# A change to a kernel

A Trainium2 kernel in raw Bass. Each change is traced through the code before it is run; then its result is given, and at the end why.

## The inputs

From the reference program:

~~~python
kernel_name = 'mk_decoder_postln_d4_seqx_r4_11e1e7'
~~~

The reference program's inputs, by name, type and shape:

~~~text
x: float32 [2, 1024, 256]
ctx_1024: float32 [2, 77, 256]
mask_S2_ik0: int32 [77]
mask_BxS2_bf0: bool [2, 77]
mask_Bx1xSxS2_ik1: int32 [2, 1, 1024, 77]
L0_attn_w_i: float32 [256]
L0_attn_w_f: float32 [256]
L0_attn_w_h: float32 [256]
L0_xattn_qkv_w: float32 [768, 256]
L0_xattn_proj_w: float32 [256, 256]
L0_xattn_proj_b: float32 [256]
L0_ffn_W_exp: float32 [256, 1024]
L0_ffn_b_exp: float32 [1024]
L0_ffn_up_weights: float32 [10, 512, 2, 2]
L0_ffn_up_bias: float32 [1024]
L0_ffn_down_weights: float32 [10, 512, 2, 2]
L0_ffn_W_con: float32 [1024, 256]
L0_ffn_b_con: float32 [256]
L0_ffn_down_bias: float32 [256]
L1_attn_Wq: float32 [256, 256]
L1_attn_bq: float32 [256]
L1_attn_Wk: float32 [256, 256]
L1_attn_bk: float32 [256]
L1_attn_Wv: float32 [256, 256]
L1_attn_bv: float32 [256]
L1_attn_Wo: float32 [256, 256]
L1_attn_bo: float32 [256]
L1_xattn_Wq: float32 [256, 256]
L1_xattn_Wk: float32 [256, 256]
L1_xattn_Wv: float32 [256, 256]
L1_xattn_Wo: float32 [256, 256]
L1_ffn_Wr: float32 [256, 8]
L1_ffn_Wg: float32 [8, 256, 512]
L1_ffn_Wu: float32 [8, 256, 512]
L1_ffn_Wd: float32 [8, 512, 256]
L1_ffn_Sg: float32 [256, 512]
L1_ffn_Su: float32 [256, 512]
L1_ffn_Sd: float32 [512, 256]
L2_attn_Wq: float32 [16, 16]
L2_attn_Wk: float32 [16, 16]
L2_attn_Wv: float32 [16, 16]
L2_attn_W_out: float32 [256, 256]
L2_attn_b_out: float32 [256]
L2_xattn_Wq: float32 [256, 64]
L2_xattn_bq: float32 [64]
L2_xattn_Wk: float32 [256, 64]
L2_xattn_bk: float32 [64]
L2_ffn_gate_W: float32 [256, 8]
L2_ffn_W1: float32 [8, 256, 128]
L2_ffn_b1: float32 [8, 128]
L2_ffn_W2: float32 [8, 128, 256]
L2_ffn_b2: float32 [8, 256]
L2_ffn_Ws1: float32 [256, 128]
L2_ffn_bs1: float32 [128]
L2_ffn_Ws2: float32 [128, 256]
L2_ffn_bs2: float32 [256]
L2_ffn_route_scale: float32 []
L3_attn_Wq: float32 [256, 256]
L3_attn_Wk: float32 [256, 256]
L3_attn_Wv: float32 [256, 256]
L3_attn_Wo: float32 [256, 256]
L3_xattn_Wq: float32 [256, 256]
L3_xattn_Wk: float32 [256, 256]
L3_xattn_Wv: float32 [256, 256]
L3_xattn_Wo: float32 [256, 256]
L3_ffn_router_w: float32 [256, 16]
L3_ffn_router_b: float32 [16]
L3_ffn_w1: float32 [16, 256, 512]
L3_ffn_b1: float32 [16, 512]
L3_ffn_w2: float32 [16, 512, 256]
L3_ffn_b2: float32 [16, 256]
~~~

## The kernel

This version passes the check below. Parts that the changes do not touch are left out, as marked.

~~~python
from contextlib import ExitStack
import concourse.bass as bass
from concourse import mybir
F32 = mybir.dt.float32
F32R = mybir.dt.float32r
BF16 = mybir.dt.bfloat16
I32 = mybir.dt.int32
U8 = mybir.dt.uint8
U32 = mybir.dt.uint32
ALU = mybir.AluOpType
ACT = mybir.ActivationFunctionType
AX = mybir.AxisListType
P = 128
D = 256
KT = D // P
NB = 2
S = 1024
T = NB * S
NT = T // P
CH = 512
NCH = T // CH
M = 77
# ... lines 23 to 39 left out
def named(**items):
    return type("Named", (), items)
def sems(nc, names):
    return named(**{n: nc.alloc_semaphore(f"{n}_{tag()}") for n in names.split()})
def sbuf(nc, st, name, shape, dt=F32):
    return st.enter_context(nc.sbuf_tensor(f"{name}_{tag()}", shape, dt))
def sbuf_right(nc, st, name, shape, dt=F32):
    return st.enter_context(nc.sbuf_tensor(f"{name}_{tag()}", shape, dt, side="right"))
def psum(nc, st, name, shape, dt=F32):
    return st.enter_context(nc.psum_tensor(f"{name}_{tag()}", shape, dt))
# ... lines 50 to 53 left out
def constants(nc, env, st, dram):
# ... lines 55 to 59 left out
    def load_x(sp, i):
        k, b = i // NB, i % NB
        sp.dma_start(env.xT[:, k, b * S:(b + 1) * S], dram.xT[k * P:(k + 1) * P, b * S:(b + 1) * S]).then_inc(x_in[i], 16)
# ... lines 63 to 70 left out
    def run(pool):
# ... lines 72 to 110 left out
    return named(load_x=load_x, load_pads=load_pads, pads=pads, run=run, minus=minus, x_in=x_in,
                 ident_shaped=s.ident_shaped, minus_shaped=s.minus_shaped)
def attention_front(nc, env, st, dram, w_count, folded=False):
# ... lines 114 to 116 left out
    first = sbuf_right(nc, st, "first", [P, 2, 2, S], F32R)
# ... lines 118 to 121 left out
    loaded = [n for n in ("bq", "bk") if n in dram]
# ... lines 123 to 125 left out
    def load(sp):
        for i, n in enumerate(("bq", "bk")):
            if n in dram:
                sp.dma_start(bias[:, i, :], dram[n]).then_inc(s.bias_ready, 16)
        if bv is not None:
            sp.dma_start(bv[:, :], dram["bv"].partition_broadcast(P)).then_inc(s.bv_loaded, 16)
# ... lines 132 to 136 left out
    def fold(pe, bank):
# ... lines 138 to 160 left out
    def keep(act, bank, i, stored):
# ... lines 162 to 199 left out
def plain_front(nc, env, st, w_count):
    dense = sbuf_right(nc, st, "dense", [P, 2, S])
    first = sbuf_right(nc, st, "first", [P, 2, S])
# ... lines 203 to 206 left out
    def load(sp):
        pass
# ... lines 209 to 222 left out
    def keep(act, bank, i, stored):
# ... lines 224 to 245 left out
    return named(dense=dense, first=first, s=s, load=staticmethod(load), clear=staticmethod(clear), project=staticmethod(project),
                 keep=staticmethod(keep), lower=None, copy=staticmethod(copy), copy_keys=staticmethod(copy_keys),
                 copy_queries=staticmethod(copy_queries), await_copies=staticmethod(await_copies))
def row_norm(nc, env, products, rows=None, kept=True, ahead=None, masks=None, route=None, front=None):
# ... lines 250 to 254 left out
    with ExitStack() as st:
# ... lines 256 to 267 left out
        if masks:
            ahead, make = masks(st)
# ... lines 270 to 383 left out
        def _(act):
# ... lines 385 to 397 left out
            for q in range(NT // 2):
# ... lines 399 to 403 left out
                if front and q in (3, 4, 5, 7):
                    front.keep(act, front_ps[:, :], (3, 4, 5, 7).index(q), s.stored)
            store(NT - 2)
            store(NT - 1)
def turned(env, y):
    def products(pe, t, out, kept):
        for k in range(KT):
            mm = pe.matmul(out[:, k * P:(k + 1) * P], y(k, t), env.ident[:, :], start=(k == 0), stop=kept,
                           skip_group_check=True)
        return mm
    return products
# ... lines 415 to 426 stand in the diff
    seeds = sbuf(nc, st, "seeds", [P, 2, SUB])
    spots = sbuf(nc, st, "spots", [P, 2, P // SUB])
    spread = sbuf(nc, st, "spread", [P, len(FOLDS), NB8, P])
    up_rows = sbuf(nc, st, "up_rows", [P, NB8, D + 1])
    down_rows = sbuf(nc, st, "down_rows", [P, NB8, D])
# ... lines 432 to 442 stand in the diff
    def steps_done(i):
        return 4 * (i + 1) + i // STEPS + 1
    def load(sp):
        def up_coefs(first, n):
            for i in range(first, first + n):
                if i >= RU:
                    sp.wait_ge(s.u_step, steps_done(i - RU))
                sp.dma_start(coef_u[:, i % RU], dram["coef"][i]).then_inc(u_ready[i % RU], 16)
        def down_coefs(first, n):
            for i in range(first, first + n):
                if i >= RD:
                    sp.wait_ge(s.d_step, steps_done(i - RD))
                sp.dma_start(coef_d[:, i % RD], dram["coef"][2 * STEPS + i]).then_inc(d_ready[i % RD], 16)
        begin.load_x(sp, 0)
        down_coefs(0, 1)
        up_coefs(0, 1)
        begin.load_x(sp, 1)
        down_coefs(1, 1)
# ... lines 461 to 479 stand in the diff
        sp.dma_start(down_rows[:, :, :], dram["fold_down"].rearrange("(f n) d -> n f d", n=P)).then_inc(s.down_back, 16)
        sp.wait_ge(s.up_kept, 2)
        sp.dma_start(dram["fold_up"].rearrange("(f n) d -> n f d", n=P), up_rows[:, :, :]).then_inc(s.up_stored, 16)
# ... lines 483 to 496 stand in the diff
        by_high = env.ident[:, :].rearrange("p (c i) -> p c i", i=P // SUB)
        dve.tensor_reduce(seeds[:, 0, :], by_low.rearrange("p a j -> p j a"), AX.X, ALU.add).then_inc(s.marked, 1)
        dve.tensor_reduce(spots[:, 0, :], by_low, AX.X, ALU.add).then_inc(s.marked, 1)
        dve.tensor_reduce(seeds[:, 1, :], by_high, AX.X, ALU.add).then_inc(s.marked, 1)
        dve.tensor_reduce(spots[:, 1, :], by_high.rearrange("p c i -> p i c"), AX.X, ALU.add).then_inc(s.marked, 1)
        dve.wait_ge(s.marked, 4)
    def chain(eng, n):
        high, down = n in (1, 2), n // 2
        y, tmp = small[:, down], part[:, down]
        step, done = (s.d_step, s.down_spread) if down else (s.u_step, s.up_spread)
        eng.tensor_copy(y, over(seeds[:, int(high), :], NB8)).then_inc(step, 1)
        for t in range(STEPS):
            i = n % 2 * STEPS + t
            stride = 2 ** (STEPS - 1 - t if down else t)
            now = coef_d[:, i % RD] if down else coef_u[:, i % RU]
# ... lines 512 to 514 left out
            if down:
                eng.wait_ge(d_ready[i % RD], 16 * (i // RD + 1))
            else:
                eng.wait_ge(u_ready[i % RU], 16 * (i // RU + 1))
            eng.wait_ge(step, steps_done(i) - 4)
            for x in range(2):
                eng.tensor_tensor(pairs(tmp, x), pairs(y, 1 - x), pairs(par, x), ALU.mult).then_inc(step, 1)
            eng.wait_ge(step, steps_done(i) - 2)
            eng.tensor_tensor(y, y, own, ALU.mult).then_inc(step, 1)
# ... lines 524 to 537 left out
    def run(pool):
# ... lines 539 to 544 left out
    def products(pe):
# ... lines 546 to 551 left out
        pe.wait_ge(s.up_spread, 1)
        for f in range(NB8):
            mm = pe.matmul(B[:, f, :], spread[:, 0, f, :], up_rows[:, f, 0:D], start=True, stop=True)
        mm.then_inc(s.first_up, 1)
# ... lines 556 to 559 left out
        pe.wait_ge(s.down_spread, 2)
        pe.wait_ge(s.down_back, 16)
        pe.wait_ge(s.up_kept, 2)
        for f in range(NB8):
            mm = pe.matmul(A[:, f, :], spread[:, 3, f, :], down_rows[:, f, :], start=(f % 2 == 0), stop=True, skip_group_check=True)
        mm.then_inc(s.second_down, 1)
        pe.wait_ge(s.up_spread, 2)
# ... lines 567 to 572 left out
        pe.wait_ge(begin.minus_shaped, 1)
        pe.wait_ge(s.con_high, 1)
        for f in range(NB8):
            mm = pe.matmul(A[:, f, :], begin.minus[:, :], fold.con_hi[:, f, :].bitcast(F32), start=False, stop=True, skip_group_check=True)
        mm.then_inc(s.con_left, 1)
        pe.wait_ge(s.con_low, 1)
# ... lines 579 to 589 stand in the diff
    def keep_first_up(act):
        act.wait_ge(s.first_up, 1)
        act.wait_ge(s.first_bias, 1)
        act.activation(up_rows[:, :, 0:D], B[:, :, :], ACT.Copy).then_inc(s.up_kept, 1)
        act.activation(up_rows[:, :, D], A[:, 0, 0:NB8], ACT.Copy).then_inc(s.up_kept, 1)
    def keep_down_high(act):
        act.wait_ge(s.second_down, 1)
        act.activation(fold.con_hi[:, :, :], A[:, :, :], ACT.Copy).then_inc(s.con_high, 1)
    def keep_down_low(act):
        act.wait_ge(s.con_left, 1)
        act.activation(fold.con_lo[:, :, :], A[:, :, :], ACT.Copy).then_inc(s.con_low, 1)
    def keep_up_high(act):
        act.wait_ge(s.second_up, 1)
        act.activation(high_w, up_w, ACT.Copy).then_inc(s.w_high, 1)
    def keep_up_low(act):
        act.wait_ge(s.w_left, 1)
        act.activation(low_w, up_w, ACT.Copy).then_inc(s.w_low, 1)
# ... lines 607 to 615 stand in the diff
        h_out = sbuf(nc, st, "h_out", [P, KT, T])
        s = sems(nc, "loaded negated abs_done exp_done ln_done relu_done soft_done diff_done gates_done half_done sig_done "
                         "top_done v_done scanned")
        with ExitStack() as inner:
            mag = sbuf(nc, inner, "mag", [P, 2, 2, S])
            relu = sbuf(nc, inner, "relu", [P, 2, 2, S])
            diff = h_out[:, :, :].rearrange("p k (b s) -> p (k b) s", b=NB)
            gate = sbuf(nc, inner, "gate", [P, 2, 2, S])
# ... lines 624 to 630 stand in the diff
            def _(sp):
                for n in "fih":
                    sp.dma_start(w[n][:, :], dram["w_" + n]).then_inc(s.loaded, 16)
                beside.load(sp)
            @block.gpsimd
            def _(pool):
                begin.run(pool)
                beside.run(pool)
            @block.tensor
            def _(pe):
                beside.products(pe)
            @block.scalar
            def _(act):
                def sides(n):
# ... lines 645 to 647 left out
                    act.wait_ge(begin.x_in[n], 16)
                    if n >= 2:
                        act.wait_ge(s.diff_done, n - 1)
                    for a, g in enumerate("fi"):
                        act.activation(mag[:, z, a, :], x, ACT.Abs, scale=w[g][:, k:k + 1]).then_inc(s.abs_done, 1)
                    for a, g in enumerate("fi"):
                        act.activation(relu[:, z, a, :], x, ACT.Relu, scale=neg[g][:, k:k + 1]).then_inc(s.relu_done, 1)
# ... lines 655 to 660 left out
                def gates(n):
# ... lines 662 to 665 left out
                    act.activation(low[:, z, :], env.xT[:, k, b * S:(b + 1) * S], ACT.Sigmoid, scale=w["h"][:, k:k + 1]).then_inc(s.sig_done, 1)
# ... lines 667 to 670 left out
                    act.activation(gate[:, z, 0, :], diff[:, n, :], ACT.Sigmoid, scale=-1.0).then_inc(s.gates_done, 1)
                act.wait_ge(s.loaded, 48)
# ... lines 673 to 679 left out
                beside.first_down(act)
                sides(2)
                beside.first_up(act)
# ... lines 683 to 688 left out
                beside.down_high(act)
                gates(1)
                beside.down_low(act)
# ... lines 692 to 699 stand in the diff
                dve.wait_ge(s.loaded, 48)
                for g in "fi":
                    dve.tensor_scalar(neg[g][:, :], w[g][:, :], -1.0, None, ALU.mult).then_inc(s.negated, 1)
# ... lines 703 to 709 left out
                def hidden(n):
                    k, b = items[n]
                    dve.wait_ge(begin.x_in[n], 16)
                    dve.tensor_scalar(hid[:, n % 2, :], env.xT[:, k, b * S:(b + 1) * S], w["h"][:, k:k + 1], 0.5, ALU.mult, ALU.add)\
                       .then_inc(s.half_done, 1)
                def scan(n):
# ... lines 716 to 722 left out
                    dve.tensor_tensor(hid[:, z, :], hid[:, z, :], gate[:, z, 1, :], ALU.mult).then_inc(s.v_done, 1)
                    dve.wait_ge(s.v_done, n + 1)
                    dve.wait_ge(s.gates_done, 2 * n + 2)
                    dve.tensor_tensor_scan(h_out[:, k, b * S:(b + 1) * S], gate[:, z, 0, :], hid[:, z, :], 0.0,
                                           ALU.mult, ALU.add).then_inc(s.scanned, 1)
                beside.chain(dve, 2)
                hidden(0)
# ... lines 730 to 737 stand in the diff
                    if n >= 2:
# ... lines 739 to 760 stand in the diff
        inv = sbuf(nc, st, "inv", [P, UNITS, QT])
        pr = sbuf(nc, st, "pr", [P, UNITS, QT, M])
# ... lines 763 to 771 stand in the diff
            block = inner.enter_context(nc.Block())
# ... lines 773 to 783 stand in the diff
            @block.tensor
            def _(pe):
                def scores(u):
                    if u >= 2:
                        pe.wait_ge(s.sub_done, u - 1)
                    b = u * QT // HT
                    for t in range(QT):
                        tok = (u * QT + t) * P
                        for k in range(KT):
                            mm = pe.matmul(score_ps[:, u % 2, t, 0:M], env.xT[:, k, tok:tok + P], qkT[:, k, b * M:(b + 1) * M],
                                           start=(k == 0), stop=(k == KT - 1), skip_group_check=True)
                    mm.then_inc(s.score_ready, 1)
                def turn(u):
                    pe.wait_ge(s.exp_done, u + 1)
                    if u >= 2:
                        pe.wait_ge(s.turned_kept, u - 1)
                    for t in range(QT):
                        mm = pe.transpose(turn_ps[0:M, u % 2, t, :], pr[:, u, t, :], env.ident[:, :])
# ... lines 802 to 808 stand in the diff
                        if n >= 2 and i % 2 == 0:
                            pe.wait_ge(s.out_kept, 2 * (n - 1))
# ... lines 811 to 836 stand in the diff
                        scores(u + 2)
                    if u + 1 < UNITS:
                        turn(u + 1)
                    outputs(u)
            @block.scalar
            def _(act):
                def exponent(u):
                    act.wait_ge(s.sub_done, u + 1)
                    act.activation(pr[:, u], sc[:, u % 2], ACT.Exp, scale=scale).then_inc(s.exp_done, 1)
                def keep_outputs(u):
                    act.wait_ge(s.inv_done, u + 1)
                    for t in range(QT):
# ... lines 849 to 851 left out
                        act.activation(o[:, i, :], out_ps[:, n % 2, i % 2, :], ACT.Copy, scale=inv[:, u, t:t + 1]).then_inc(s.out_kept, 1)
# ... lines 853 to 859 left out
            def _(dve):
                def soften(u):
                    dve.wait_ge(s.score_ready, u + 1)
                    dve.tensor_reduce(rowmax[:, u, :], score_ps[:, u % 2, :, 0:M], AX.X, ALU.max).then_inc(s.max_done, 1)
                    dve.wait_ge(s.max_done, u + 1)
                    if u >= 2:
                        dve.wait_ge(s.exp_done, u - 1)
                    dve.tensor_tensor(sc[:, u % 2], score_ps[:, u % 2, :, 0:M], last(rowmax[:, u, :], M), ALU.subtract)                       .then_inc(s.sub_done, 1)
                def weigh(u):
                    dve.wait_ge(s.exp_done, u + 1)
                    dve.tensor_reduce(rowsum[:, u, :], pr[:, u], AX.X, ALU.add).then_inc(s.sum_done, 1)
                    dve.wait_ge(s.sum_done, u + 1)
                    dve.reciprocal(inv[:, u, :], rowsum[:, u, :]).then_inc(s.inv_done, 1)
# ... lines 873 to 890 stand in the diff
                        soften(u + 2)
                    if u + 1 < UNITS:
                        weigh(u + 1)
# ... lines 894 to 897 left out
        def proj(pe, t, out, kept):
# ... lines 899 to 903 left out
        row_norm(nc, env, proj, rows=rows, kept=False)
def butterfly_ffn(nc, env, dram, fold, ahead, front):
    NF = FF // P
    with ExitStack() as st:
        x_hi, x_lo = (room[:, :, :, :].rearrange("p a b s -> p (a b s)").rearrange("p (k t) -> p k t", k=KT) for room in (front.parts, front.first))
# ... lines 909 to 1014 left out
def stacked_attention(nc, env, dram, kind, scale, w_count, front, ahead=None):
# ... lines 1016 to 1031 left out
    wq, wk, wv = env.w3[:, 0], env.w3[:, 1], env.w3[:, 2]
# ... lines 1033 to 1085 left out
    with ExitStack() as st:
# ... lines 1087 to 1089 left out
        with ExitStack() as inner:
# ... lines 1091 to 1250 left out
            def _(pe):
# ... lines 1252 to 1287 left out
                def group(step, p, c):
                    pack = steps[step % nS] if step is not None else []
                    chunk = chunks[c % nC] if c is not None else []
                    if pack:
                        g = step // nS
                        if step:
                            pe.wait_ge(s.exp_done, 2 * (step - 1) + p + 1)
                        if p == 0 and opens[step % nS]:
                            pe.wait_ge(c_loaded[half_of[step % nS]], 32 * (g + 1))
                    if chunk:
                        gm = c // nC
                        if p == 0 and c in (0, TH):
                            front.await_copies(pe, c // TH)
                        elif p == 0 and c % nC == 0:
                            pe.wait_ge(*stacks_done(gm))
                        t, k0, k1, _ = chunk[0]
                    for side in range(2 if pack else 0):
                        j, lo, hi, _ = pack[0]
                        rows = slice(64 * side, 64 * (side + 1))
                        mm = pe.matmul(st_ps[:, p, side, 0:hi - lo], stack_of(1, g)[rows, p, j * P:(j + 1) * P], stack_of(0, g)[rows, p, lo:hi],
                                       start=True, stop=True, skip_group_check=True)
                        if side:
                            mm.then_inc(s.s_ready, 1)
                    for side in range(2 if chunk else 0):
                        key = ("piece", c, 2 * (1 - p) + side)
                        room(key)
                        rows = slice(64 * side, 64 * side + HP)
                        pe.matmul(spot(key)[:, 0:k1 - k0], stack_of(0, gm)[rows, 1 - p, t * P:(t + 1) * P],
                                  stack_of(1, gm)[rows, 1 - p, k0:k1], start=True, stop=True, skip_group_check=True).then_inc(s.dve_filled, 1)
# ... lines 1317 to 1378 left out
            def _(act):
                def keep(what, k, x):
# ... lines 1381 to 1400 left out
                def keep_values(k, x):
                    key = ("values", k, x)
                    act.wait_ge(s.act_filled, filled(key))
                    if k >= 2:
                        act.wait_ge(s.av_done, 2 * nS * (k - 1))
                    act.activation(v[:, k % 2, 2 * x:2 * x + 2, :, 0:HD], spot(key)[:, 0:D].rearrange("p (i h d) -> p i h d", i=2, h=H // 2),
                                   ACT.Copy).then_inc(s.act_freed, 1)
# ... lines 1408 to 1436 left out
            def _(dve):
                def pieces(c, heads):
                    g, i = divmod(c, nC)
                    for a in heads:
# ... lines 1441 to 1445 left out
                        if kind == "causal" and k1 == (t + 1) * P:
                            dve.tensor_tensor_reduce(out=masked[:, a, 0:k1 - k0], in0=spot(key)[:, 0:k1 - k0], in1=env.causal_wide[:, CH - (k1 - k0):],
                                                     scale=1.0, scalar=-3e38, op0=ALU.add, op1=ALU.max,
# ... lines 1449 to 1452 left out
                def keep_values(k, x):
                    key = ("values", k, x)
                    m = units[2 * k][1] // 2
                    dve.wait_ge(s.dve_filled, filled(key))
                    if k >= 2:
                        dve.wait_ge(s.av_done, 2 * nS * (k - 1))
                    dve.tensor_tensor(v[:, k % 2, 2 * x:2 * x + 2, :, 0:HD], spot(key)[:, 0:D].rearrange("p (i h d) -> p i h d", i=2, h=H // 2),
                                      over(bv[:, m * P:(m + 1) * P], 2).rearrange("p i (h d) -> p i h d", h=H // 2), ALU.add)\
                       .then_inc(s.dve_freed, 1)
# ... lines 1462 to 1479 left out
                def turned(step):
                    hc = step // nS * HALVES + half_of[step % nS]
                    dve.wait_ge(s.av_done, step + 1)
                    if hc:
                        dve.wait_ge(s.divided, hc)
                    dve.transpose(byq[:, :], acc[:, :]).then_inc(s.turned, 1)
                    dve.wait_ge(s.turned, hc + 1)
                    dve.reciprocal(inv[:, :], byq[:, :].rearrange("p (n r) -> p n r", r=2 * HD)[:, :, HD]).then_inc(s.inverted, 1)
# ... lines 1488 to 1517 left out
        row_norm(nc, env, project, ahead=ahead)
def self_attention(nc, env, dram, kind, scale, w_count, front, ahead=None, masks=None):
# ... lines 1520 to 1532 left out
    wq, wk, wv = env.w3[:, 0], env.w3[:, 1], env.w3[:, 2]
# ... lines 1534 to 1584 left out
    with ExitStack() as st:
# ... lines 1586 to 1588 left out
        with ExitStack() as inner:
# ... lines 1590 to 1693 left out
            def _(pe):
# ... lines 1695 to 1716 left out
                def group(step, p, c):
# ... lines 1718 to 1820 left out
            def _(act):
                def keep(what, k, x):
# ... lines 1823 to 1833 left out
                def keep_values(b, x):
                    key = ("values", b, x)
                    act.wait_ge(s.act_filled, filled(key))
                    act.activation(v[:, b, x, :, 0:HD], spot(key)[:, 0:D].rearrange("p (h d) -> p h d", h=H), ACT.Copy)\
                       .then_inc(s.act_freed, 1)
# ... lines 1839 to 1861 left out
            def _(dve):
# ... lines 1863 to 1900 left out
                def keep_values(b, x):
                    key = ("values", b, x)
                    dve.wait_ge(s.dve_filled, filled(key))
                    dve.tensor_tensor(v[:, b, x, :, 0:HD], spot(key)[:, 0:D].rearrange("p (h d) -> p h d", h=H),
                                      bv[:, :].rearrange("p (h d) -> p h d", h=H), ALU.add).then_inc(s.dve_freed, 1)
# ... lines 1906 to 1923 left out
                def turned(step):
                    hc = step // nS * HALVES + half_of[step % nS]
                    dve.wait_ge(s.av_done, step + 1)
                    if hc:
                        dve.wait_ge(s.divided, hc)
                    dve.transpose(byq[:, :], acc[:, :]).then_inc(s.turned, 1)
                    dve.wait_ge(s.turned, hc + 1)
                    dve.reciprocal(inv[:, :], byq[:, :].rearrange("p (n r) -> p n r", r=2 * HD)[:, :, HD]).then_inc(s.inverted, 1)
# ... lines 1932 to 1960 left out
        row_norm(nc, env, project, ahead=ahead, masks=masks)
def cross_attention(nc, env, dram, kind, hd, scale, weights, w_count, mask=None, ahead=None, route=None, split=None, early=None):
    G = HD // hd
# ... lines 1964 to 1973 left out
    WQ = NX // 2 * DR
    W = NX * P
    flat = weights
    wq = flat[:, 0:KT * WQ].rearrange("p (k n) -> p k n", k=KT)
    wk = flat[:, KT * WQ:KT * (WQ + W)].rearrange("p (k n) -> p k n", k=KT)
# ... lines 1979 to 1985 left out
    with ExitStack() as st:
        wo = sbuf(nc, st, "wo", [P, KT, D]) if G == 1 else None
        o = sbuf(nc, st, "o", [P, KT, T])
        with ExitStack() as inner:
# ... lines 1990 to 2047 left out
            def _(pe):
                def keys(u):
                    for k in range(KT):
                        mm = pe.matmul(st_ps[:, u, 0:NB * M], wk[:, k, u * P:(u + 1) * P], env.ctxT[:, k, :],
                                       start=(k == 0), stop=(k == KT - 1))
                    mm.then_inc(s.k_ready, 1)
                def values():
                    for b in range(NB):
                        for k in range(KT):
                            rows = env.ctxT[:, k, b * M:(b + 1) * M]
                            if G == 1:
                                mm = pe.matmul(max_ps[0:M, 0, b * D:(b + 1) * D], rows, wv[:, k, :], start=(b == 0 and k == 0),
                                               stop=(k == KT - 1), skip_group_check=True)
                            else:
                                mm = pe.matmul(max_ps[0:M, 0, b * D + k * P:b * D + (k + 1) * P], rows, env.ident[:, :],
                                               start=(b == 0 and k == 0), stop=True, skip_group_check=True)
                    mm.then_inc(s.v_ready, 1)
# ... lines 2065 to 2160 left out
            def _(act):
                def keep(n, h):
# ... lines 2163 to 2170 left out
                def keys(u):
                    act.wait_ge(s.k_ready, u + 1)
                    act.activation(kT[:, u].rearrange("p b m -> p (b m)"), st_ps[:, u, 0:NB * M], ACT.Identity, bias=bk[:, u:u + 1])\
                       .then_inc(s.k_kept, 1)
# ... lines 2175 to 2200 left out
            def _(dve):
# ... lines 2202 to 2212 left out
                def evacuate(g, h, gg):
                    b, u = units[g]
                    n = (g * HALVES + h) * G + gg
                    half, group = (gg, u) if G == 2 else (u % 2, u // 2)
# ... lines 2217 to 2265 left out
def expert_split(nc, st, dram, NG, per, F):
# ... lines 2267 to 2269 left out
    def opened(inner):
        raw = sbuf(nc, inner, "raw", [P, NG, NWE])
        s = sems(nc, "loaded0 loaded1 loaded2 hi_done lo_done")
        loaded = (s.loaded0, s.loaded1, s.loaded2)
        def load(sp):
            for e in range(NG):
                up = raw[:, e, 0:KT * per * F].rearrange("p (k f) -> p k f", k=KT)
                sp.dma_start(up, dram["W1"][e].rearrange("(k p) f -> p k f", p=P)).then_inc(loaded[e], 16)
                down = raw[:, e, KT * per * F:].rearrange("p (f n) -> p f n", n=D)
                sp.dma_start(down, dram["W2"][e].rearrange("(f p) n -> p f n", p=P)).then_inc(loaded[e], 16)
        def keep(act, e):
# ... lines 2281 to 2285 left out
        return named(load=staticmethod(load), keep=staticmethod(keep), lower=staticmethod(lower))
    return named(hi=hi, lo=lo, NG=NG, per=per, F=F, opened=staticmethod(opened))
def dense_moe(nc, env, dram, E, topk, split, ahead, opening):
# ... lines 2289 to 2294 left out
    with ExitStack() as st:
        y = sbuf(nc, st, "y", [P, KT, T])
        y_bias = sbuf(nc, st, "y_bias", [P, KT])
        with ExitStack() as inner:
# ... lines 2299 to 2337 left out
            def _(sp):
# ... lines 2339 to 2347 left out
                for q in range(TURNS // HV):
                    c, e = divmod(q, NG)
                    first = 0 if q else 1
# ... lines 2351 to 2404 left out
            def _(act):
                def keep(j):
# ... lines 2407 to 2486 left out
def routed_moe(nc, env, dram, E, K, F, glu, shared, out=None, ahead=None, front=None, early=None):
# ... lines 2488 to 2502 left out
    RU = 8 if glu else 6
# ... lines 2504 to 2511 left out
    with ExitStack() as st:
# ... lines 2513 to 2529 left out
        begin = sbuf(nc, st, "begin", [P, E])
# ... lines 2531 to 2578 left out
        A = psum(nc, st, "A", [P, 4, CH])
# ... lines 2580 to 2607 left out
        def down_rows(j):
# ... lines 2609 to 2817 left out
        def _(act_e):
# ... lines 2819 to 2832 left out
            def keep(u):
# ... lines 2834 to 2845 left out
            for j in range(NBLK):
# ... lines 2847 to 2855 left out
                else:
# ... lines 2857 to 2864 left out
                    if j < 2:
                        act_e.wait_ge(s.gT_ready, j + 1)
                        for a in range(2):
                            at = j * (T // 2) + a * CH
                            kept = act_e.activation(gT[:, at:at + CH], A[0:E, 1 + 2 * a, :], ACT.Copy)
# ... lines 2870 to 3060 left out
def decoder(nc, d, out, stages=STAGES):
    def group(prefix):
        return {n[len(prefix):]: a for n, a in d.items() if n.startswith(prefix)}
    def space(prefix):
        return named(**group(prefix))
    with ExitStack() as st:
        env = named(
            w_ready=nc.alloc_semaphore("w_ready"), wide=sbuf(nc, st, "wide", [P, d["L1x_W"].shape[1]]), pad_dram=d["pad_mask"],
# ... lines 3069 to 3076 left out
        env.causal_qk = env.causal_wide[:, CH - P:]
        env.w3 = env.wide[:, 0:3 * KT * D].rearrange("p (a k n) -> p a k n", a=3, k=KT)
        env.fold = env.w3[:, 0, 1, 0:P]
        env.logits = env.wide[:, 3 * KT * D:3 * KT * D + NT * 16]
        def weights_of(prefix):
            def load(sp):
                for i, n in enumerate(("Wq", "Wk", "Wv")):
                    sp.dma_start(env.w3[:, i], d[prefix + n].rearrange("(k p) n -> p k n", p=P)).then_inc(env.w_ready, 16)
            return load
        def shared_weights(prefix):
            def load(sp):
                for i, n in enumerate(("Wq", "Wk", "Wv")):
                    sp.dma_start(env.w3[:, i, 0, 0:P], d[prefix + n]).then_inc(env.w_ready, 16)
            return load
        def layer0_and_first_attentions():
            right = ExitStack()
            with ExitStack() as ws:
# ... lines 3094 to 3106 stand in the diff
        def cross_weights(prefix, to):
            def load(sp):
                sp.dma_start(to, d[prefix + "W"]).then_inc(env.w_ready, 16)
            return load
        def first_attentions(front, right):
            stacked_attention(nc, env, group("L1a_"), "causal", float(HD ** -0.5), 48, front, ahead=cross_weights("L1x_", env.wide[:, :]))
            right.close()
        def first_routed(right):
            with ExitStack() as ws:
                w = sbuf(nc, ws, "w", [P, 4, d["L1f_S"].shape[1]])
                shared_loaded = nc.alloc_semaphore("shared_loaded")
                def load(sp):
                    sp.dma_start(w[:, 3, :], d["L1f_S"]).then_inc(shared_loaded, 16)
                cross_attention(nc, env, group("L1x_"), "xcausal", HD, float(HD ** -0.5), env.wide[:, :], 64,
                                route=named(Wr=d["L1f_Wr"], E=8, b=None), early=load)
                front = attention_front(nc, env, right, group("L2a_"), 112, folded=True)
                with nc.cleanup_on_exit():
                    routed_moe(nc, env, group("L1f_"), 8, 2, 512, True, True, ahead=shared_weights("L2a_"), front=front, early=named(w=w, loaded=shared_loaded))
            return front
        def routed_and_middle_attentions():
# ... lines 3127 to 3130 left out
            mask = named(qk=staticmethod(lambda b, t: env.pad_qk[:, b, :]), kq=staticmethod(lambda b: env.pad_kq[:, b, :]))
# ... lines 3132 to 3139 left out
        def last_attentions(front, right):
            with ExitStack() as ms:
# ... lines 3142 to 3144 left out
                def masks(st):
# ... lines 3146 to 3148 left out
                    def load(sp):
                        cross_weights("L3x_", wx[:, :])(sp)
                        for b in range(NB):
                            sp.dma_start(raw_qk[:, b], d["mask_qk"][b].rearrange("(t p) m -> p t m", p=P)).then_inc(s.qk_loaded, 16)
                        for b in range(NB):
                            sp.dma_start(raw_kq[:, b, :], d["mask_kq"][b]).then_inc(s.kq_loaded, 16)
# ... lines 3155 to 3162 left out
                mask = named(qk=staticmethod(lambda b, t: seen_qk[:, b, t, :]), kq=staticmethod(lambda b, lo, hi: seen_kq[:, b, lo:hi]))
# ... lines 3164 to 3173 left out
def layouts(i):
# ... lines 3175 to 3231 left out
    for p, q in (("L1x_", "L1_xattn_"), ("L3x_", "L3_xattn_")):
        wq, wk, wv = (a[q + n].T for n in ("Wq", "Wk", "Wv"))
# ... lines 3234 to 3282 left out
~~~

## The check

Each version is built for the chip and then run in the instruction-level simulator with its race detector on. The run must end, and the outputs must be finite and agree with the reference within bounds. A version can fail by a data race, a semaphore race, a deadlock, NaN or inf, wrong values, a read of memory that it has not written, or a refusal by the build. The simulator fills memory that was never written with NaN and refuses most reads of bytes that still belong to an earlier tile. The race detector takes semaphore waits and drains, with what follows from them, as order. Queue order serves between TensorE's matmuls and transposes, except in the row-tile case below; on another engine it does not order a compute instruction's write after an earlier compute instruction's read, whatever the distance. It also counts as data races, when nothing orders them, two engines on one PSUM bank and 32-partition quadrant, reads included; two matmuls from different row tiles of one tiling mode into one bank and quadrant; and two Pool instructions in which different Q7 cores both read or both write the same 16 partitions, the cores being counted from each operand's start partition. A wait on an engine's compute instruction covers its earlier compute instructions. Most reads of SBUF or PSUM bytes last written under another tensor's name are refused, padding included.

## Change 1, to the kernel above

~~~diff
--- before.py
+++ after.py
@@ -415,12 +415,12 @@
 FF = 1024
 NS = 10
 FOLDS = ("up_low", "up_high", "down_high", "down_low")
-def folding(nc, env, st, dram, fold, begin):
+def folding(nc, env, st, dram, fold, begin, wide):
     SUB = 32
     NB8 = FF // P
     STEPS = 5
     coef_u = env.w3[:, :, :, :].rearrange("p i o (f j) -> p i o f j", j=SUB)
-    RU, RD = 3, 6
+    RU, RD = 3, 4
     coef_d = sbuf(nc, st, "coef_d", [P, RD, 2, NB8, SUB])
     small = sbuf(nc, st, "small", [P, 2, NB8, SUB])
     part = sbuf(nc, st, "part", [P, 2, NB8, SUB])
@@ -432,11 +432,11 @@
     ups = sbuf(nc, st, "ups", [P, 3, NB8])
     A = psum(nc, st, "A", [P, NB8, D])
     B = psum(nc, st, "B", [P, NB8, D])
-    s = sems(nc, "coef_u0 coef_u1 coef_u2 coef_d0 coef_d1 coef_d2 coef_d3 coef_d4 coef_d5 u_step d_step up_loaded down_loaded up_bias_loaded marked up_spread down_spread "
+    s = sems(nc, "coef_u0 coef_u1 coef_u2 coef_d0 coef_d1 coef_d2 coef_d3 u_step d_step up_loaded down_loaded up_bias_loaded marked up_spread down_spread "
                  "first_up first_bias second_up second_bias first_down second_down up_kept bias_kept bias_done down_kept "
                  "up_stored up_back bias_stored bias_back down_stored down_back con_high con_low con_left w_high w_low w_left x_loaded")
     u_ready = (s.coef_u0, s.coef_u1, s.coef_u2)
-    d_ready = (s.coef_d0, s.coef_d1, s.coef_d2, s.coef_d3, s.coef_d4, s.coef_d5)
+    d_ready = (s.coef_d0, s.coef_d1, s.coef_d2, s.coef_d3)
     up_w = B[:, :, :].rearrange("p (k a) (b n) -> p k (a b) n", k=KT, b=2)
     high_w = fold.up_hi[:, :, :].rearrange("p k (n r) -> p k r n", r=NB8)
     low_w = fold.up_lo[:, :, :].rearrange("p k (n r) -> p k r n", r=NB8)
@@ -461,19 +461,20 @@
         up_coefs(1, 1)
         down_coefs(2, 2)
         up_coefs(2, 1)
+        sp.dma_start(down_rows[:, :, :], dram["W_con"]).then_inc(s.down_loaded, 16)
+        begin.load_x(sp, 2)
         down_coefs(4, 1)
-        sp.dma_start(down_rows[:, :, :], dram["W_con"]).then_inc(s.down_loaded, 16)
         up_coefs(3, 1)
-        begin.load_x(sp, 2)
         begin.load_x(sp, 3)
         up_coefs(4, 1)
         sp.dma_start(up_rows[:, :, :], dram["W_expT"]).then_inc(s.up_loaded, 16)
         sp.dma_start(ups[:, 0, :], dram["up_bias"]).then_inc(s.up_bias_loaded, 16)
         up_coefs(5, 1)
-        down_coefs(5, 5)
+        down_coefs(5, 4)
         up_coefs(6, 2)
         sp.wait_ge(s.down_kept, 1)
         sp.dma_start(dram["fold_down"].rearrange("(p r) d -> p r d", p=P), down_rows[:, :, :]).then_inc(s.down_stored, 16)
+        down_coefs(9, 1)
         up_coefs(8, 1)
         begin.load_pads(sp)
         sp.wait_ge(s.down_stored, 16)
@@ -483,14 +484,15 @@
         up_coefs(9, 1)
         sp.wait_ge(s.up_stored, 16)
         sp.dma_start(up_rows[:, :, :], dram["fold_up"].rearrange("(p r) d -> p r d", p=P)).then_inc(s.up_back, 16)
+        sp.wait_ge(s.up_spread, 2)
+        wide.load(sp)
         sp.dma_start(env.x[:, :, :], dram["x"].rearrange("(t p) d -> p t d", p=P)).then_inc(s.x_loaded, 16)
-        sp.dma_start(env.ctxT[:, :, :], dram["ctxT"].rearrange("(k p) t -> p k t", p=P)).then_inc(s.x_loaded, 16)
         sp.wait_ge(s.bias_done, 1)
         sp.dma_start(dram["fold_bias"].rearrange("(p r) -> p r", p=P), ups[:, 1, :]).then_inc(s.bias_stored, 16)
         sp.wait_ge(s.bias_stored, 16)
         sp.dma_start(fold.up_b[:, :], dram["fold_bias"].rearrange("(f n) -> n f", n=P), allow_slow_non_contiguous=True).then_inc(s.bias_back, 16)
         sp.wait_ge(s.bias_back, 16)
-        sp.wait_ge(s.x_loaded, 32)
+        sp.wait_ge(s.x_loaded, 16)
     def marks(dve):
         dve.wait_ge(begin.ident_shaped, 1)
         by_low = env.ident[:, :].rearrange("p (a j) -> p a j", j=SUB)
@@ -579,11 +581,15 @@
         for r in range(NB8):
             mm = pe.matmul(A[:, 0, r:r + 1], spread[:, 1, r, :], up_rows[:, r, D:D + 1], start=True, stop=True)
         mm.then_inc(s.second_bias, 1)
+        pe.wait_ge(s.bias_kept, 1)
+        wide.keys(pe, A)
         pe.wait_ge(s.w_high, 1)
         for k in range(KT):
             for r in range(NB8):
                 mm = pe.matmul(up_w[:, k, r, :], begin.minus[:, :], high_w[:, k, r, :].bitcast(F32), start=False, stop=True, skip_group_check=True)
         mm.then_inc(s.w_left, 1)
+        wide.queries(pe, A)
+        wide.values(pe, A)
     def keep_first_down(act):
         act.wait_ge(s.first_down, 1)
         act.activation(down_rows[:, :, :], A[:, :, :], ACT.Copy).then_inc(s.down_kept, 1)
@@ -607,9 +613,9 @@
     def keep_second_bias(act):
         act.wait_ge(s.second_bias, 1)
         act.activation(ups[:, 2, :], A[:, 0, 0:NB8], ACT.Copy).then_inc(s.bias_kept, 1)
-    return named(load=load, marks=marks, chain=chain, run=run, products=products, first_up=keep_first_up, first_down=keep_first_down,
+    return named(A=A, load=load, marks=marks, chain=chain, run=run, products=products, first_up=keep_first_up, first_down=keep_first_down,
                  down_high=keep_down_high, down_low=keep_down_low, up_high=keep_up_high, up_low=keep_up_low, second_bias=keep_second_bias)
-def min_gru(nc, env, dram, weights, fold, ahead, first):
+def min_gru(nc, env, dram, weights, fold, wide, first):
     with ExitStack() as st:
         w = {n: sbuf(nc, st, f"w_{n}", [P, KT]) for n in "fih"}
         neg = {n: sbuf(nc, st, f"neg_{n}", [P, KT]) for n in "fi"}
@@ -624,7 +630,7 @@
             low = sbuf(nc, inner, "low", [P, 2, S])
             hid = sbuf(nc, inner, "hid", [P, 2, S])
             begin = constants(nc, env, inner, first)
-            beside = folding(nc, env, inner, weights, fold, begin)
+            beside = folding(nc, env, inner, weights, fold, begin, wide)
             block = inner.enter_context(nc.Block())
             items = [(k, b) for k in range(KT) for b in range(NB)]
             @block.sync
@@ -692,8 +698,11 @@
                 gates(2)
                 beside.up_high(act)
                 beside.second_bias(act)
+                wide.keep_keys(act, beside.A)
                 gates(3)
                 beside.up_low(act)
+                wide.keep_queries(act, beside.A)
+                wide.keep_values(act, beside.A)
             @block.vector
             def _(dve):
                 beside.marks(dve)
@@ -730,8 +739,9 @@
                 hidden(1)
                 soften(0)
                 soften(1)
+                beside.chain(dve, 3)
                 begin.pads(dve)
-                beside.chain(dve, 3)
+                wide.mark(dve)
                 soften(2)
                 soften(3)
                 for n in range(len(items)):
@@ -739,22 +749,66 @@
                         dve.wait_ge(s.scanned, n - 1)
                         hidden(n)
                     scan(n)
-        row_norm(nc, env, turned(env, lambda k, t: h_out[:, k, t * P:(t + 1) * P]), ahead=ahead)
-def wide_cross(nc, env, dram, loaded):
+        row_norm(nc, env, turned(env, lambda k, t: h_out[:, k, t * P:(t + 1) * P]))
+def wide_keys(nc, env, st, dram, ctxT):
+    NK = NB * M
+    wkT, wq, wvT = env.w3[:, 0], env.w3[:, 1], env.w3[:, 2]
+    mask_i = sbuf(nc, st, "mask_i", [M, 1], I32)
+    keep = sbuf(nc, st, "keep", [M, 1])
+    keyT = sbuf(nc, st, "keyT", [P, KT, NK])
+    qkT = sbuf(nc, st, "qkT", [P, KT, NK])
+    v = sbuf(nc, st, "v", [M, NB, D])
+    s = sems(nc, "loaded mask_loaded kept key_ready key_kept qk_ready qk_kept v_ready")
+    def load(sp):
+        sp.dma_start(mask_i[:, :], dram["mask"].rearrange("(m a) -> m a", a=1)).then_inc(s.mask_loaded, 16)
+        for i, n in enumerate(("wkT", "wq", "wvT")):
+            sp.dma_start(env.w3[:, i], dram[n].rearrange("(k p) n -> p k n", p=P)).then_inc(s.loaded, 16)
+        sp.dma_start(env.ctxT[:, :, :], ctxT.rearrange("(k p) t -> p k t", p=P)).then_inc(s.loaded, 16)
+    def mark(dve):
+        dve.wait_ge(s.mask_loaded, 16)
+        dve.tensor_scalar(keep[:, :], mask_i[:, :], 0, None, ALU.not_equal).then_inc(s.kept, 1)
+    def keys(pe, A):
+        pe.wait_ge(s.loaded, 64)
+        for m in range(KT):
+            for k in range(KT):
+                mm = pe.matmul(A[:, 2 * m, 0:NK], wkT[:, k, m * P:(m + 1) * P], env.ctxT[:, k, :], start=(k == 0), stop=(k == KT - 1))
+        mm.then_inc(s.key_ready, 1)
+    def keep_keys(act, A):
+        act.wait_ge(s.key_ready, 1)
+        for m in range(KT):
+            kept = act.activation(keyT[:, m, :], A[:, 2 * m, 0:NK], ACT.Copy)
+        kept.then_inc(s.key_kept, 1)
+    def queries(pe, A):
+        pe.wait_ge(s.key_kept, 1)
+        for m in range(KT):
+            for k in range(KT):
+                mm = pe.matmul(A[:, 4 + 2 * m, 0:NK], wq[:, k, m * P:(m + 1) * P], keyT[:, k, :], start=(k == 0), stop=(k == KT - 1))
+        mm.then_inc(s.qk_ready, 1)
+    def keep_queries(act, A):
+        act.wait_ge(s.qk_ready, 1)
+        for m in range(KT):
+            act.activation(qkT[:, m, :], A[:, 4 + 2 * m, 0:NK], ACT.Copy)
+    def values(pe, A):
+        for b in range(NB):
+            for k in range(KT):
+                mm = pe.matmul(A[0:M, 2 * b, :], env.ctxT[:, k, b * M:(b + 1) * M], wvT[:, k, :], start=(k == 0), stop=(k == KT - 1))
+        mm.then_inc(s.v_ready, 1)
+    def keep_values(act, A):
+        act.wait_ge(s.v_ready, 1)
+        act.wait_ge(s.kept, 1)
+        for b in range(NB):
+            act.activation(v[:, b, :], A[0:M, 2 * b, :], ACT.Copy, scale=keep[:, 0:1])
+    return named(load=load, mark=mark, keys=keys, keep_keys=keep_keys, queries=queries, keep_queries=keep_queries, values=values,
+                 keep_values=keep_values, qkT=qkT, v=v)
+def wide_cross(nc, env, dram, wide):
     scale = float(32 ** -0.5)
-    NK = NB * M
     HT = NT // NB
     QT = HT // 2
     UNITS = NT // QT
-    wkT, wq, wvT = env.w3[:, 0], env.w3[:, 1], env.w3[:, 2]
+    qkT, v = wide.qkT, wide.v
     with ExitStack() as st:
         projT = sbuf(nc, st, "projT", [P, KT, D])
         proj_b = sbuf(nc, st, "proj_b", [P, KT])
-        mask_i = sbuf(nc, st, "mask_i", [M, 1], I32)
-        keep = sbuf(nc, st, "keep", [M, 1])
-        keyT = sbuf(nc, st, "keyT", [P, KT, NK])
-        qkT = sbuf(nc, st, "qkT", [P, KT, NK])
-        v = sbuf(nc, st, "v", [M, NB, D])
         sc = sbuf(nc, st, "sc", [P, 2, QT, M])
         rowmax = sbuf(nc, st, "rowmax", [P, UNITS, QT])
         rowsum = sbuf(nc, st, "rowsum", [P, UNITS, QT])
@@ -763,9 +817,8 @@
         prT = sbuf(nc, st, "prT", [M, UNITS, QT, P])
         o = sbuf(nc, st, "o", [P, NT, D])
         with ExitStack() as inner:
-            s = sems(nc, "proj_loaded kept key_ready key_kept qk_ready qk_kept v_ready v_kept score_ready max_done sub_done "
+            s = sems(nc, "proj_loaded score_ready max_done sub_done "
                          "exp_done sum_done inv_done turned turned_kept out_ready out_kept moved")
-            small_ps = psum(nc, inner, "small_ps", [P, 2, CH])
             score_ps = psum(nc, inner, "score_ps", [P, 2, QT, P])
             turn_ps = psum(nc, inner, "turn_ps", [P, 2, QT, P])
             out_ps = psum(nc, inner, "out_ps", [P, 2, 2, D])
@@ -773,11 +826,10 @@
             @block.sync
             def _(sp):
                 sp.dma_start(proj_b[:, :], dram.proj_b).then_inc(s.proj_loaded, 16)
-                sp.dma_start(mask_i[:, :], dram.mask.rearrange("(m a) -> m a", a=1)).then_inc(s.proj_loaded, 16)
                 sp.dma_start(projT[:, :, :], dram.projT.rearrange("(k p) n -> p k n", p=P)).then_inc(s.proj_loaded, 16)
             @block.gpsimd
             def _(pool):
-                pool.wait_ge(s.proj_loaded, 48)
+                pool.wait_ge(s.proj_loaded, 32)
                 pool.wait_ge(s.score_ready, UNITS)
                 for k in range(KT):
                     pool.tensor_scalar(env.xT[:, k, :], env.xT[:, k, :], proj_b[:, k:k + 1], None, ALU.add).then_inc(s.moved, 1)
@@ -802,7 +854,6 @@
                     mm.then_inc(s.turned, 1)
                 def outputs(u):
                     pe.wait_ge(s.turned_kept, u + 1)
-                    pe.wait_ge(s.v_kept, 1)
                     for t in range(QT):
                         i = u * QT + t
                         n = i // 2
@@ -811,26 +862,8 @@
                         mm = pe.matmul(out_ps[:, n % 2, i % 2, :], prT[:, u, t, :], v[:, u * QT // HT, :], start=True, stop=True, skip_group_check=True)
                         if i % 2:
                             mm.then_inc(s.out_ready, 1)
-                pe.wait_ge(loaded, 48)
-                for m in range(KT):
-                    for k in range(KT):
-                        mm = pe.matmul(small_ps[:, m, 0:NK], wkT[:, k, m * P:(m + 1) * P], env.ctxT[:, k, :],
-                                       start=(k == 0), stop=(k == KT - 1))
-                mm.then_inc(s.key_ready, 1)
-                pe.wait_ge(s.key_kept, 1)
-                for m in range(KT):
-                    for k in range(KT):
-                        mm = pe.matmul(small_ps[:, m, 0:NK], wq[:, k, m * P:(m + 1) * P], keyT[:, k, :],
-                                       start=(k == 0), stop=(k == KT - 1))
-                mm.then_inc(s.qk_ready, 1)
-                pe.wait_ge(s.qk_kept, 1)
                 scores(0)
                 scores(1)
-                for b in range(NB):
-                    for k in range(KT):
-                        mm = pe.matmul(small_ps[0:M, b, 0:D], env.ctxT[:, k, b * M:(b + 1) * M], wvT[:, k, :],
-                                       start=(k == 0), stop=(k == KT - 1))
-                mm.then_inc(s.v_ready, 1)
                 turn(0)
                 for u in range(UNITS):
                     if u + 2 < UNITS:
@@ -873,18 +906,9 @@
                 def keep_turned(u):
                     dve.wait_ge(s.turned, u + 1)
                     dve.tensor_copy(prT[:, u].rearrange("m t p -> m (t p)"), turn_ps[0:M, u % 2].rearrange("m t p -> m (t p)"))                       .then_inc(s.turned_kept, 1)
-                dve.wait_ge(s.key_ready, 1)
-                dve.tensor_copy(keyT[:, :, :], small_ps[:, :, 0:NK]).then_inc(s.key_kept, 1)
-                dve.wait_ge(s.qk_ready, 1)
-                dve.tensor_copy(qkT[:, :, :], small_ps[:, :, 0:NK]).then_inc(s.qk_kept, 1)
-                dve.wait_ge(s.proj_loaded, 48)
-                dve.tensor_scalar(keep[:, :], mask_i[:, :], 0, None, ALU.not_equal).then_inc(s.kept, 1)
                 soften(0)
                 soften(1)
                 weigh(0)
-                dve.wait_ge(s.v_ready, 1)
-                dve.wait_ge(s.kept, 1)
-                dve.tensor_scalar(v[:, :, :], small_ps[0:M, :, 0:D], keep[:, 0:1], None, ALU.mult).then_inc(s.v_kept, 1)
                 keep_turned(0)
                 for u in range(UNITS):
                     if u + 2 < UNITS:
@@ -3094,13 +3118,10 @@
                 fold = named(up_hi=sbuf(nc, ws, "up_hi", [P, KT, FF], F32R), up_lo=sbuf(nc, ws, "up_lo", [P, KT, FF], F32R),
                              con_hi=sbuf(nc, ws, "con_hi", [P, FF // P, D], F32R), con_lo=sbuf(nc, ws, "con_lo", [P, FF // P, D], F32R),
                              up_b=sbuf(nc, ws, "up_b", [P, FF // P]))
-                with nc.cleanup_on_exit():
-                    wide_loaded = nc.alloc_semaphore("wide_loaded")
-                    def wide_weights(sp):
-                        for i, n in enumerate(("wkT", "wq", "wvT")):
-                            sp.dma_start(env.w3[:, i], d["L0x_" + n].rearrange("(k p) n -> p k n", p=P)).then_inc(wide_loaded, 16)
-                    min_gru(nc, env, group("L0a_"), dict(group("L0f_"), x=d["in_x"], ctxT=d["in_ctxT"]), fold, wide_weights, space("in_"))
-                    wide_cross(nc, env, space("L0x_"), wide_loaded)
+                with nc.cleanup_on_exit(), ExitStack() as wk:
+                    wide = wide_keys(nc, env, wk, group("L0x_"), d["in_ctxT"])
+                    min_gru(nc, env, group("L0a_"), dict(group("L0f_"), x=d["in_x"]), fold, wide, space("in_"))
+                    wide_cross(nc, env, space("L0x_"), wide)
                 front = attention_front(nc, env, right, group("L1a_"), 48)
                 butterfly_ffn(nc, env, space("L0f_"), fold, weights_of("L1a_"), front)
             first_attentions(front, right)
~~~

### Trace

1. The diff, in its order.
 - `folding` takes `wide`. `RD` goes 6 to 4, with four `coef_d` slots and semaphores.
 - `load`: W_con and `load_x(2)` come before `down_coefs(4, 1)`; `down_coefs(5, 5)` becomes (5, 4), with (9, 1) after the `fold_down` store. `wide.load` follows a wait on `up_spread` 2. `x_loaded` is now one DMA, waited at 16.
 - `products` gains keys, queries and values in PSUM `A`.
 - ACT gains `keep_keys`, `keep_queries`, `keep_values`. DVE runs `chain(dve, 3)` before `pads`, then `wide.mark`.
 - `wide_keys` owns `mask_i`, `keep`, `keyT`, `qkT`, `v`. `wide_cross` loses that work, `small_ps` and several waits; `proj_loaded` goes 48 to 32.
 - The decoder opens `wk` around `min_gru` and `wide_cross`.

2. Does the four-slot ring keep its counts? `steps_done(i)` is 4(i+1)+i//5+1. Load 4 into slot 0 waits `d_step` 5, the end of step 0 (one copy plus four). Loads 5 to 8 wait 9, 13, 17, 21, all reached inside `chain(dve, 2)`. Load 9 into slot 1 waits `steps_done(5)` = 26: 21, one copy, four. The consumer waits `16 * (i // RD + 1)`: load 4 gives 32 on `coef_d0`, load 8 gives 48, load 9 gives 48 on `coef_d1`. Each slot's next DMA is issued after the step that waited for its previous one, so increments cannot mix.

3. Can sp and DVE lock through load 9? sp stops for 26, which needs `chain(dve, 3)` step 5. Before it DVE has `hidden(0)`, `hidden(1)`, `soften(0)`, `soften(1)`, fed by `load_x` 0 and 1. Had `begin.pads` stayed first there would be a cycle, because `begin.load_pads(sp)` comes after load 9; the diff puts `beside.chain(dve, 3)` before `begin.pads(dve)`. The preceding `down_kept` needs ACT's `first_down`, before `sides(2)`, with PE taking `down_spread` 1 from chain 2. No cycle in the printed order.

4. Does `wide.mark(dve)` block too long? It waits for the mask, issued after `up_spread` 2. sp needs `up_kept` 2: ACT's `first_up` follows only `sides(2)`, whose `diff_done` 1 comes from `soften(0)`, already past. `up_coefs(8)` and (9) wait for Pool's `u_step`, and `up_spread` 2 is Pool's second chain. None of these needs `soften(2)`, which stands behind `mark`. DVE goes on.

5. Does `wide.load` overwrite live bytes? `coef_u` is a view of the whole `env.w3`. PE pairs `up_spread` 1 and 2 with the first and second up products, so 2 follows the second up chain; its multiplies read the last coefficients, and a wait on a compute instruction covers the earlier compute instructions of that engine. Each multiply waited `u_ready`, so every coefficient DMA landed. The increment's own line is left out. `ctxT` joins the three weights on `loaded`: 4 × 16 = 64, the number `keys` waits for.

6. PSUM. `A` is 8 rows of 1 KiB: rows 0–1 are bank 0, 2–3 bank 1, 4–5 bank 2, 6–7 bank 3; `B` is the other four banks.
 - `keys` writes rows 0 and 2 (154 columns). ACT's last whole read of `A`, `keep_down_low`, is covered by `pe.wait_ge(s.con_low, 1)`, and the bias read of row 0 by `pe.wait_ge(s.bias_kept, 1)`.
 - `queries` writes rows 4 and 6, after `key_kept`.
 - `values` writes 256 columns of rows 0 and 2, the banks `keep_keys` read; `key_kept` on the last activation covers both reads.
 - `keep_queries` then reads banks 2 and 3 while `values` writes 0 and 1: disjoint. `w_left` works in `B`, which `keep_up_low` reads after its wait.
 Each group opens with start on k = 0 and closes on k = 1, with no other group open in its bank. The Trainium skill says that a first matmul clears the bits of its bank's written quadrants only, so sums survive.

7. ACT against PE. ACT: `up_high`, `second_bias`, `keep_keys`, `gates(3)`, `up_low`, `keep_queries`, `keep_values`. PE: second bias, wait `bias_kept`, keys, wait `w_high`, `w_left`, queries, values. `w_high` is raised before `bias_kept`; `keep_keys` needs only keys, whose data sp sends without waiting on them. `gates(3)` needs DVE, which is past `mark`. Neither queue waits backward.

8. Are the new operands legal? `mark` reads int32 in SBUF and writes fp32 on 77 partitions, the old instruction. ACT may read PSUM, and `scale=keep[:, 0:1]` is a per-partition pointer on partitions 0–76, ordered by `kept`. Matmul inputs are fp32 SBUF with 128 contraction rows. `queries` contracts `keyT` over 256 as the removed code did, and the values take the same mask factor. The arithmetic is unchanged.

9. Removed waits in `wide_cross`: `loaded`, `key_kept`, `qk_kept`, `v_kept`, `kept`. `qkT` and `v` are written in `min_gru`'s block and read two blocks later, with `row_norm` between. `keep_queries` raises no semaphore; order rests on the block boundary, the same order on which `turned` reads DVE's `h_out` without a wait on `scanned`. Both tensors stay allocated under one name in `wk`. Pool's 32 counts `proj_b` and `projT`.

10. `chain(dve, 3)` opens with an unwaited copy into `small`, after chain 2's reads. Does moving `pads` away remove an order? `chain`'s tail and `soften` are left out, so this stays undecided; `soften` also lies between the two chains in both versions.

11. Space. Two `coef_d` slots of 2 × 8 × 32 × 4 = 2048 bytes free 4096. Added: 4 + 4 + 1232 + 1232 + 2048 = 4520. The growth is 424 bytes before padding during `min_gru`. `env` and `constants` allocations are left out, so the total cannot be formed; the printed buffers are large, leaving some doubt. PSUM shrinks in `wide_cross`.

12. No fault follows from the printed lines. The riskiest new access is the weight DMA into `env.w3` over `coef_u`, closed by `sp.wait_ge(s.up_spread, 2)`; next is reuse of `A`, closed by `bias_kept` and `key_kept`. Remaining doubt is the 424 bytes and left-out chain lines. The forecast is a pass.

Verdict before the run: it passes the check (chance of passing: 78 in 100).

### Result

The version passed the check. It also gave the right result on a Trainium2 chip.

## Why change 1 passed

A near version deadlocked:

~~~text
DeadlockException: Deadlock detected!
simulate(): machine quiescent with 15 timeline(s) still parked — deadlock:
  Core 0: DVE waits for SP, SP waits for DVE.
  Core 0: DVE is stuck at I-530 (TensorScalarPtr, kernel.py:69): pad_loaded_72 (Sem132) is 0 and must be >= 64. SP I-95 (DMACopy, kernel.py:65) would add 16, but comes 2 instructions after I-92, where SP is stuck; 3 mor
~~~

From that version to this one:

~~~diff
--- before.py
+++ after.py
@@ -740,7 +740,7 @@
                 soften(0)
                 soften(1)
+                beside.chain(dve, 3)
                 begin.pads(dve)
                 wide.mark(dve)
-                beside.chain(dve, 3)
                 soften(2)
                 soften(3)
~~~

The riskiest place is DVE's order once `RD` is 4. On SP, `down_coefs(9, 1)` comes before `begin.load_pads(sp)`. With four slots, load 9 waits `steps_done(9 - 4)` = 26 on `d_step`. `chain(dve, 2)` ends at 21, so 26 needs the first copy and four more increments of `chain(dve, 3)`. In this version `beside.chain(dve, 3)` stands before `begin.pads(dve)`: DVE reaches 26, SP issues load 9 and then the pad loads, and `pads` completes.

The near version runs `pads` and `mark` before that chain. The message has DVE stuck with `pad_loaded_72 (Sem132) is 0 and must be >= 64`, while SP I-95, which would add 16, comes after I-92, where SP is stuck. The message does not print I-92, but it says that SP waits for DVE, and of SP's waits ahead of `begin.load_pads(sp)` only load 9's asks for a `d_step` count above the 21 that DVE has reached. DVE then needs SP's pad loads, and SP needs DVE's chain 3. The moved line is the only difference.

The kernel before the change also ran `pads` first. `RD` = 6 protected it: load 9 waited only 17, inside chain 2.

The deciding rule comes from the code and the message: a queue stopped at a wait issues nothing behind it, so two queues must not each hold the other's increment behind their own wait.

The trace in hindsight. The forecast was right. Step 3 decided it and predicted the very cycle the near version met; the 21 and 26 of step 2, on which it rests, recount correctly. Step 4's "follows only `sides(2)`" is false: `beside.first_down(act)` also precedes `first_up`, which waits `first_up` and `first_bias` itself; step 3 had cleared `first_down`. Step 9's list of removed waits is short: DVE's waits on `key_ready`, `qk_ready`, `v_ready` and `proj_loaded` 48 went too; the first three moved to ACT.

Steps 3, 4, 5 and 9 rest partly on left-out lines: `down_spread`, Pool's `run`, the raising of `up_spread`, and `row_norm`'s blocks. The result settles for this version the space doubt of step 11 (4520 − 4096 = 424 bytes) and, in the simulator, the chain order of step 10; the chip run gave right values.

To carry over. When a ring of DMA slots shrinks, recompute which consumer step each later load waits for, then check that what the loading queue issues behind that load is not awaited by the consumer's engine before that step.
